# A change to a kernel

A Trainium2 kernel in raw Bass. Each change is traced through the code before it is run; then its result is given, and at the end why.

## The inputs

From the reference program:

~~~python
kernel_name = 'mk_sandwich_d1_jaxref_r8_a56e11'
_drawn_inputs = setup_inputs
def setup_inputs(seed: int=0):
    np.random.seed(seed)
    _w = jnp.asarray
    def _L0_attn_setup():
        import jax, jax.numpy as jnp
        import numpy as np
        DIM = 128
        BATCH = 4
        SEQ = 512
        key = jax.random.key(seed)
        ks = jax.random.split(key, 5)
        s = 1.0 / np.sqrt(DIM)
        x = jax.random.normal(ks[0], (BATCH, SEQ, DIM), dtype=jnp.float32)
        W_in = jax.random.uniform(ks[1], (DIM, DIM), jnp.float32, -s, s)
        b_in = jax.random.uniform(ks[2], (DIM,), jnp.float32, -s, s)
        W_out = jax.random.uniform(ks[3], (DIM, DIM), jnp.float32, -s, s)
        b_out = jax.random.uniform(ks[4], (DIM,), jnp.float32, -s, s)
        decay = jnp.float32(0.25)
        mix = jnp.float32(0.5)
        return {'x': x, 'W_in': W_in, 'b_in': b_in, 'W_out': W_out, 'b_out': b_out, 'decay': decay, 'mix': mix}
    _L0_attn_in = _L0_attn_setup()
    def _L0_ffn_setup():
        import jax, jax.numpy as jnp
        import numpy as np
        E = 8
        TOPK = 2
        D = 128
        F = 512
        B, S = (2, 64)
        def _gmm(x, W, expert_onehot):
            return jnp.einsum('te,td,edf->tf', expert_onehot, x, W)
        key = jax.random.key(seed)
        k1, k2, k3, k4, k5 = jax.random.split(key, 5)
        scale_d = 1.0 / np.sqrt(D)
        scale_f = 1.0 / np.sqrt(F)
        return {'inputs': jax.random.normal(k1, (B, S, D), jnp.float32), 'gate_kernel': jax.random.normal(k2, (D, E), jnp.float32) * scale_d, 'w0': jax.random.normal(k3, (E, D, F), jnp.float32) * scale_d, 'w1': jax.random.normal(k4, (E, D, F), jnp.float32) * scale_d, 'wo': jax.random.normal(k5, (E, F, D), jnp.float32) * scale_f}
    _L0_ffn_in = _L0_ffn_setup()
    _d = {'L0_attn_x': _L0_attn_in['x'], 'L0_attn_W_in': _L0_attn_in['W_in'], 'L0_attn_b_in': _L0_attn_in['b_in'], 'L0_attn_W_out': _L0_attn_in['W_out'], 'L0_attn_b_out': _L0_attn_in['b_out'], 'L0_attn_decay': _L0_attn_in['decay'], 'L0_attn_mix': _L0_attn_in['mix'], 'L0_ffn_gate_kernel': _L0_ffn_in['gate_kernel'], 'L0_ffn_w0': _L0_ffn_in['w0'], 'L0_ffn_w1': _L0_ffn_in['w1'], 'L0_ffn_wo': _L0_ffn_in['wo']}
    _x0 = _d['L0_attn_x']
    _d['L0_attn_x'] = jax.random.normal(jax.random.fold_in(jax.random.key(seed), 1), (8, 512, 128), dtype=_x0.dtype)
    del _x0
    return _d
def setup_inputs(seed=0):
    import zlib
    import numpy as np
    out = dict(_drawn_inputs(seed))
    spreads = {}
    factors = {}
    for name, (base, spread) in spreads.items():
        noise = np.random.default_rng([zlib.crc32(name.encode()), seed]).standard_normal(out[name].shape)
        drawn = base * np.exp(spread * noise) if base else spread * noise
        out[name] = jnp.asarray(drawn.astype(out[name].dtype))
    for name, factor in factors.items():
        out[name] = (out[name] * factor).astype(out[name].dtype)
    return out
~~~

## The kernel

This version passes the check below. Parts that the changes do not touch are left out, as marked.

~~~python
from contextlib import ExitStack
import concourse.bass as bass
from concourse import mybir
F32 = mybir.dt.float32
F32R = mybir.dt.float32r
BF16 = mybir.dt.bfloat16
I32 = mybir.dt.int32
U32 = mybir.dt.uint32
ALU = mybir.AluOpType
ACT = mybir.ActivationFunctionType
AX = mybir.AxisListType
P = 128
B, S, D = 8, 512, 128
E, F, K = 8, 512, 2
T = B * S
G = S // P
FC = F // P
EPS = 1e-5
REGION = T + P
ROW = D + 3
TILES = T * K // P + E - 1
SPARE = TILES - T * K // P
NO_PAIR = 2 * K * T
WCOLS = E * F
W_CHUNKS = WCOLS // D
BIAS_ROWS = 96
STEP = 8
PHASES = B - 1
EARLY_TILES = STEP * 3 // 2 - (E - 1)
FULL_TILES = STEP * (PHASES - 1)
LAST_TILES = TILES - FULL_TILES
FIRST_OLD_TILES = FULL_TILES + STEP
OLD_TILES = FULL_TILES + STEP + E - 1
CLASSES = 3
ROUNDS = range(PHASES - 1)
RING = 16
Y_SLOTS = 4
ROWS = 3
REST = 6
X_LOADS = 5
# ... lines 41 to 47 stand in the diff
                    gate_in, w0_in, w1_in, wo_in, out):
    ctx = ExitStack()
    with ctx:
        def sb(name, shape, dt=F32):
            return ctx.enter_context(nc.sbuf_tensor("sb_" + name, shape, dt))
        def sem(name):
            return ctx.enter_context(nc.semaphore(name))
        def pair(name, shape, dt=F32):
            return [sb(f"{name}{n}", shape, dt) for n in range(2)]
        expert_rows = nc.dram_tensor("expert_rows", [E * REGION + SPARE * P, ROW], F32)
        pair_rows = nc.dram_tensor("pair_rows", [T * K, D], F32)
        x = sb("x", [P, B * G, D])
        w_raw = sb("w_raw", [P, 3 * WCOLS])
        w_raw_chunks = w_raw[:].rearrange("p (c d) -> p c d", d=D)
        w_parts = sb("w_parts", [P, 2 * W_CHUNKS, 2, D], F32R)
        w_inT = sb("w_inT", [P, D])
        w_outT = sb("w_outT", [P, D])
        gate = sb("gate", [P, E])
        b_in = sb("b_in", [P, 1])
        b_rows = sb("b_rows", [BIAS_ROWS, D])
        b_part = [sb(f"b_part{n}", [BIAS_ROWS, D], BF16) for n in range(3)]
# ... lines 69 to 89 left out
        stats1, stats2, stats3 = (pair(f"stats{n}_", [P, G, 6]) for n in (1, 2, 3))
        mv1, mv2, mv3 = (pair(f"mv{n}_", [P, G, 2]) for n in (1, 2, 3))
        sd1, sd2, sd3 = (pair(f"sd{n}_", [P, G]) for n in (1, 2, 3))
        rs1, rs2, rs3 = (pair(f"rs{n}_", [P, G]) for n in (1, 2, 3))
# ... lines 94 to 97 left out
        nm1, nm3 = (pair(f"nm{n}_", [P, G]) for n in (1, 3))
# ... lines 99 to 106 left out
        top8 = pair("top8_", [P, G, 8])
        choice8 = pair("choice8_", [P, G, 8], U32)
        choice_f = pair("choice_f", [P, K, G])
        onehot = pair("onehot", [P, K, G, E], BF16)
        taken = pair("taken", [P, G + 1, E], BF16)
        rank_f = pair("rank_f", [P, G, E])
        place4 = pair("place4_", [P, K, G, E])
        place = [sb(f"place{n}", [P, K, G], I32) for n in range(ROWS)]
        count_i = pair("count_i", [P, E], I32)
# ... lines 116 to 125 left out
            ("avail_c", CLASSES * E), ("ends_c", CLASSES * E + 1)))
        clipped_c, take_c = (sb(n, [P, w]) for n, w in (
            ("clipped_c", 2 * E + 1), ("take_c", 2 * E)))
        second_class, third_class = (sb(n, [P, LAST_TILES]) for n in (
            "second_class", "third_class"))
        used = sb("used", [P, E + 1])
        avail = sb("avail", [P, E])
        ends = sb("ends", [P, E + 1])
        clipped = sb("clipped", [P, E + 1])
        take = sb("take", [P, E])
        skip = sb("skip", [P, E])
        past, past_skip = (sb(n, [P, LAST_TILES, CLASSES * E]) for n in ("past", "past_skip"))
        skipped = sb("skipped", [P, LAST_TILES])
        tile_expert = sb("tile_expert", [P, TILES])
        tile_chunk_i = sb("tile_chunk_i", [P, TILES], I32)
        tile_row_i = sb("tile_row_i", [P, TILES], I32)
        pad_start_i = sb("pad_start_i", [P, E], I32)
        taken_rows = sb("taken_rows", [P, RING, ROW])
        y_rows = [sb(f"y_rows{n}", [P, D]) for n in range(Y_SLOTS)]
        not_first = sb("not_first", [P, PAIRS])
        tanh_gap, signed = pair("tanh_gap", [P, PAIRS]), sb("signed", [P, PAIRS])
# ... lines 147 to 152 stand in the diff
        pair_cols = G * K * D
        pairs_in = [w_raw[:, 4 * F + n * pair_cols:4 * F + (n + 1) * pair_cols] for n in range(6)]
        pairs_in += [early[:, n * pair_cols:(n + 1) * pair_cols] for n in range(2)]
        def pairs_of(first, end):
            if first >= 6:
                return early[:, (first - 6) * pair_cols:(end - 6) * pair_cols]
            return w_raw[:, 4 * F + first * pair_cols:4 * F + end * pair_cols]
        def half_of_pairs(b, k):
            return pairs_in[b].rearrange("p (j k d) -> p j k d", k=K, d=D)[:, :, k, :]
        stats4 = sb("stats4", [P, B * G, 6])
        mv4 = sb("mv4", [P, B * G, 2])
        sd4, rs4, nm4 = (sb(n, [P, B * G]) for n in ("sd4", "rs4", "nm4"))
        bank = [ctx.enter_context(nc.psum_tensor(f"bank{n}", [P, 512], F32)) for n in range(8)]
        p_xeT, p_l1, p_l2, p_gatedT = bank[:4]
        p_y = bank[4:6]
        p_wT = bank[5]
        def p_first(b):
            return {1: bank[4], 2: bank[3]}.get(b, bank[6])
        def p_second(b):
            return bank[5] if b == 1 else bank[7]
        def before_in(bank_of, b):
            return max([n for n in range(b) if bank_of(n) is bank_of(b)], default=-1)
        s_x = [sem(f"x_in{n}") for n in range(X_LOADS)]
        s_small, s_bias_in = sem("small_in"), sem("bias_in")
        s_w_in = [sem("w0_in"), sem("w1_in"), sem("wo_in")]
        s_w_hi, s_w0_lo, s_w1_lo = sem("w_hi"), sem("w0_lo"), sem("w1_lo")
        s_pool_const, s_pool_step, s_const = sem("pool_const"), sem("pool_step"), sem("const")
        s_wT_ps, s_wT = sem("wT_ps"), sem("wT")
        s_apart = sem("waited_apart")
        names_a = ("stats1 mv1 sd1 rs1 xn1 xn1T_ps shifted mixed hidden_ps hidden states attn_ps "
                   "nm1 nm3 stats2 mv2 sd2 rs2 x1 nm2 stats3 mv3 sd3 rs3 xn2 "
                   "xn2T_ps xn2T gate_ps top8 choice choice_f onehot taken total "
                   "rank_ps rank place4 place count late2 late3 late_rs2 late_rs3")
        a = {n: sem("a_" + n) for n in names_a.split()}
# ... lines 187 to 192 stand in the diff
        names_c = ("xeT_ps x_hi x_lo l1_ps l2_ps silu gated gatedT_ps gatedT y_ps y not_first y_pair "
                   "tanh signed y_weight")
        c = {n: sem("c_" + n) for n in names_c.split()}
        s_rows_in = [sem(f"tile_in{n}") for n in range(RING)]
        s_y_sent = [sem(f"y_sent{n}") for n in range(Y_SLOTS)]
        names_d = "out_end m stats mv sd rs nm normed normed_here normed_end out x1"
        d = {n: sem("d_" + n) for n in names_d.split()}
        s_pairs_in = [sem(f"pairs_in{n}") for n in range(len(GROUPS))]
        s_half_in = [sem(f"half_in{n}") for n in range(2)]
        s_out = sem("out_written")
        def wait(eng, s, value):
            if value > 0:
                eng.wait_ge(s, value)
        def wait_apart(eng, s, value):
            eng.wait_ge(s, value).then_inc(s_apart, 1)
        EARLY_SENDS = 16 * K * G // 2
        def sent_by(b):
            return 16 * K * G * (b // ROWS + 1) - (EARLY_SENDS if b % ROWS == 1 else 0)
        def first_tile(p):
            return (0, EARLY_TILES)[p] if p < 2 else STEP * (p - 1)
        def tiles_of_phase(p):
            return range(first_tile(p), first_tile(p + 1) if p < PHASES else TILES)
        def w_split(n):
            size = 2 * W_CHUNKS // W_SPLITS
            return n * size, size
        def subtract_hi(eng, first, size):
            span = slice(first, first + size)
            return eng.tensor_tensor(w_parts[:, span, 1, :], w_raw_chunks[:, span],
                                     w_parts[:, span, 0, :].bitcast(F32), ALU.subtract)
        def low_span(n):
# ... lines 223 to 229 stand in the diff
            return half_of_pairs(n // G, 0)[:, n % G, :]
        def slots():
            for t in range(TILES + 5):
                yield t // STEP, t % STEP, t
        def is_tile(t):
            return 0 <= t < TILES
        def is_batch(b):
            return 0 <= b < B
        block = ctx.enter_context(nc.Block())
        @block.sync
        def _(sp):
            tokens = x_in.rearrange("b (j p) d -> p (b j) d", p=P)
            def load_x(n, first, end):
                sp.dma_start(x[:, first * G:end * G],
                             tokens[:, first * G:end * G]).then_inc(s_x[n], 16)
            def load_w(n, w):
                sp.dma_start(w_raw[:, n * WCOLS:(n + 1) * WCOLS].rearrange(
                    "p (e f) -> p e f", e=E), w.rearrange("e d f -> d e f")
                             ).then_inc(s_w_in[n], 16)
            load_x(0, 0, 1)
# ... lines 250 to 259 left out
            sp.dma_start(w_raw[:, 2 * WCOLS:].rearrange("p (e c n) -> p e c n", e=E, c=FC),
                         wo_in.rearrange("e (c p) n -> p e c n", p=P)).then_inc(s_w_in[2], 16)
            def load_tile(t):
                first = sp.value_load(tile_row_i[0:1, t:t + 1], min_val=0,
                                      max_val=E * REGION + (SPARE - 1) * P)
                sp.dma_start(taken_rows[:, t % RING, :],
                             expert_rows[bass.ds(first, P), :]).then_inc(s_rows_in[t % RING], 16)
            for p in range(PHASES + 1):
                if p == PHASES:
                    sp.wait_ge(a["count"], B)
                    for e in range(E):
                        first = sp.value_load(pad_start_i[0:1, e:e + 1], min_val=e * REGION,
                                              max_val=e * REGION + T)
                        sp.dma_start(expert_rows[bass.ds(first, P), :],
# ... lines 274 to 315 left out
            wait_sent(TILES)
# ... lines 317 to 331 left out
        def _(pool):
# ... lines 333 to 338 left out
            pool.affine_select(out=ident[:], in_=ident[:], compare_op=ALU.not_equal, fill=1.0,
                               base=0, pattern=[[-1, P]], channel_multiplier=1)
            pool.affine_select(out=before_b[:], in_=before_b[:], compare_op=ALU.is_gt, fill=0.0,
# ... lines 342 to 352 left out
            def late_power(k, late, b, mv, sd, rs):
                pool.wait_ge(a[f"mv{k}"], b + 1)
                pool.tensor_tensor(sd[:], mv[:, :, 1], eps[:].broadcast_to([P, G]),
                                   ALU.add).then_inc(a[f"late{k}"], 1)
                pool.wait_ge(a[f"late{k}"], late + 1)
                pool.tensor_tensor(rs[:], sd[:], minus_half[:].broadcast_to([P, G]),
                                   ALU.pow).then_inc(a[f"late_rs{k}"], 1)
# ... lines 360 to 368 left out
            def send_row(b, n):
                if not is_batch(b):
# ... lines 371 to 373 left out
                    wait_apart(pool, a["place"], b + 1)
                pool.indirect_dma_start(
                    expert_rows[:, :],
                    bass.IndirectOffsetOnAxis(ap=place[b % ROWS][:, k, j:j + 1], axis=0),
                    row[b % ROWS][:, j, :], None).then_inc(
                        s_early_sent if b == 1 and j < G // 2 else s_sent[b % ROWS], 16)
            def send_y(t):
                if not is_tile(t):
                    return
                slot, group = t % Y_SLOTS, t // PAIRS
                if t % PAIRS == 0:
                    wait_apart(pool, c["y_pair"], group + 1)
                wait_apart(pool, c["y"], t + 1)
                pool.indirect_dma_start(
                    pair_rows[:, :],
                    bass.IndirectOffsetOnAxis(
                        ap=y_pair[group % 2][:, t % PAIRS:t % PAIRS + 1], axis=0),
                    y_rows[slot][:], None, bounds_check=T * K - 1,
                    oob_is_err=False).then_inc(s_y_sent[slot], 16)
            def a_slot(k, s):
                b1, b2, sent = k + 4, k + 3, k + 2
# ... lines 395 to 403 stand in the diff
            def one_over_sd(g, first, end):
                pool.wait_ge(d["mv"], end)
                pool.tensor_tensor(
                    sd4[:, first * G:end * G], mv4[:, first * G:end * G, 1],
                    eps[:].broadcast_to([P, (end - first) * G]), ALU.add).then_inc(d["sd"], 1)
                pool.wait_ge(d["sd"], g + 1)
                pool.tensor_tensor(
                    rs4[:, first * G:end * G], sd4[:, first * G:end * G],
                    minus_half[:].broadcast_to([P, (end - first) * G]),
                    ALU.pow).then_inc(d["rs"], 1)
            for n in range(W_SPLITS // 2):
                pool.wait_ge(s_w_hi, n + 1)
                first, size = w_split(n)
                subtract_hi(pool, first, size // 2)
                subtract_hi(pool, first + size // 2, size // 2).then_inc(s_w0_lo, 1)
# ... lines 419 to 424 stand in the diff
                a_slot(k, s)
                send_y(t - 4)
                if t == FIRST_OLD_TILES + 9:
                    one_over_sd(0, *SD_GROUPS[0])
                elif t == FIRST_OLD_TILES + 11:
                    one_over_sd(1, *SD_GROUPS[1])
                elif t == FIRST_OLD_TILES + 13:
                    one_over_sd(2, *SD_GROUPS[2])
            one_over_sd(3, *SD_GROUPS[3])
        @block.scalar
        def _(act):
            for to, of in ((decay, decay_in), (mix, mix_in)):
                act.dma_start(to[:], of.rearrange("(o n) -> o n", o=1).broadcast_to(
                    [P, 1])).then_inc(s_small, 16)
            act.dma_start(w_in, w_in_in).then_inc(s_small, 16)
            act.dma_start(w_out, w_out_in).then_inc(s_small, 16)
            act.dma_start(b_in[:], b_in_in.rearrange("(p o) -> p o", o=1)).then_inc(s_small, 16)
            act.wait_ge(s_const, 1)
            act.activation(unused[:], eps[:], ACT.Sqrt)
            def root(k, b, mv, sd):
# ... lines 445 to 461 left out
            def shift(b):
# ... lines 463 to 465 left out
                act.activation(shifted[b % 2][:, 1:S], p_first(b)[:, 0:S - 1], ACT.Copy,
# ... lines 467 to 471 left out
            def normalise3(b, first, end):
                n, to = b % 2, row[b % ROWS]
                if first == 0:
# ... lines 475 to 478 left out
                    act.activation(to[:, :, D], token2_f[:, b * G:(b + 1) * G], ACT.Copy)
# ... lines 480 to 485 left out
            def turned(b):
                act.wait_ge(a["xn2T_ps"], b + 1)
                act.activation(xn2T[b % 2], p_second(b)[:], ACT.Copy).then_inc(a["xn2T"], 1)
            def round_w(n):
# ... lines 490 to 492 left out
                act.activation(w_parts[:, first:first + size, 0, :],
                               w_raw_chunks[:, first:first + size],
                               ACT.Copy).then_inc(s_w_hi, 1)
            def take_low(n):
                act.wait_ge(s_low_ps, n + 1)
                act.activation(w_parts[:, low_span(n), 1, :],
                               low_bank(n)[:].rearrange("p (c d) -> p c d", d=D),
                               ACT.Copy).then_inc(s_w1_lo, 1)
            def a_slot(k, s, part):
                b1, b2 = k + 4, k + 3
                if part == 0:
                    if s == 2 and is_batch(b1):
                        shift(b1)
                    elif s == 4 and is_batch(b1):
                        relu(b1)
                    elif s == 5 and is_batch(b2):
                        turned(b2)
                    elif s == 6 and is_batch(b1 + 1):
                        normalise1(b1 + 1, 1, 2)
                elif part == 1:
                    if s == 3 and is_batch(b2):
                        normalise3(b2, 0, 1)
                    elif s == 4 and is_batch(b2):
                        normalise3(b2, 3, 4)
                    elif s == 6 and is_batch(b1 + 1):
                        normalise1(b1 + 1, 2, 3)
                else:
                    if s == 3 and is_batch(b2):
                        normalise3(b2, 1, 3)
                    elif s == 5 and is_batch(b1 + 1):
                        normalise1(b1 + 1, 0, 1)
                    elif s == 6 and is_batch(b1 + 1):
                        normalise1(b1 + 1, 3, 4)
            def first_part(t):
# ... lines 527 to 532 stand in the diff
                    act.activation(silu[t % 2][:], p_l1[:], ACT.Silu).then_inc(c["silu"], 1)
            def gated_turned(t):
                if is_tile(t):
                    act.wait_ge(c["gatedT_ps"], t + 1)
                    act.activation(gatedT[t % 2][:], p_gatedT[:],
                                   ACT.Copy).then_inc(c["gatedT"], 1)
            def take_y(t):
                if is_tile(t):
                    act.wait_ge(c["y_ps"], t + 1)
                    wait(act, s_y_sent[t % Y_SLOTS], 16 * (t // Y_SLOTS))
                    group = t // PAIRS
                    if t % PAIRS == 0:
                        wait_apart(act, c["y_weight"], group + 1)
                    act.activation(y_rows[t % Y_SLOTS][:], p_y[t % 2][:, 0:D], ACT.Copy,
                                   scale=y_weight[group % 2][:, t % PAIRS:t % PAIRS + 1]
                                   ).then_inc(c["y"], 1)
            def tanh_of_gaps(t):
                if not is_tile(t) or (t % PAIRS != PAIRS - 1 and t != TILES - 1):
                    return
                first, group = t - t % PAIRS, t // PAIRS
                n, ring = t + 1 - first, first % RING
# ... lines 554 to 583 left out
            root(2, 0, mv2, sd2)
            relu(1)
            act.wait_ge(s_pool_const, 1)
            act.activation(minus_ident[:], ident[:], ACT.Copy, scale=-1.0).then_inc(s_minus, 1)
# ... lines 588 to 594 left out
            root(2, 1, mv2, sd2)
            round_w(3)
            relu(2)
            root(3, 1, mv3, sd3)
            normalise3(1, 0, G)
            round_w(4)
            turned(1)
            root(1, 3, mv1, sd1)
            root(1, 4, mv1, sd1)
            root(2, 2, mv2, sd2)
            round_w(5)
            round_w(6)
            normalise1(3, 0, G)
            round_w(7)
            take_low(0)
            shift(3)
            root(3, 2, mv3, sd3)
            normalise3(2, 0, G)
            root(1, 5, mv1, sd1)
            turned(2)
            take_low(1)
# ... lines 616 to 622 stand in the diff
                tanh_of_gaps(t)
                a_slot(k, s, 0)
                gate_curve(t - 1)
                a_slot(k, s, 1)
                gated_turned(t - 2)
                a_slot(k, s, 2)
                if t == FIRST_OLD_TILES + 11:
                    normalise4(0, 0, 0, 2)
                elif t == FIRST_OLD_TILES + 12:
                    normalise4(0, 0, 2, G)
                elif t == FIRST_OLD_TILES + 13:
                    normalise4(0, 1, 0, 2)
                elif t == FIRST_OLD_TILES + 14:
                    normalise4(0, 1, 2, G)
            normalise4(1, 2, 0, G)
            normalise4(1, 3, 0, G)
            normalise4(2, 4, 0, G)
            act.activation(unused[:], eps[:], ACT.Sqrt)
            root_last()
            normalise_last()
        @block.vector
        def _(dve):
# ... lines 645 to 687 left out
            def mean_var(k, b, mv, of):
                wait_apart(dve, a[f"stats{k}"], b + 1)
                for j in range(G):
                    last = dve.bn_aggr(mv[b % 2][:, j, :], of[b % 2][:, j, :])
                last.then_inc(a[f"mv{k}"], 1)
# ... lines 693 to 739 left out
            def sums2(b):
                wait_apart(dve, a["attn_ps"], b + 1)
                for j in range(G):
                    last = dve.bn_stats(stats2[b % 2][:, j, :],
                                        p_first(b)[:, j * D:(j + 1) * D])
                last.then_inc(a["stats2"], 1)
            def residual(b):
                inverse(2, b, ROOT2, sd2, rs2)
                for j in range(G):
                    last = dve.scalar_tensor_tensor(
                        out=x_tile(b, j), in0=p_first(b)[:, j * D:(j + 1) * D],
                        scalar=rs2[b % 2][:, j:j + 1], in1=x_tile(b, j), op0=ALU.mult,
                        op1=ALU.add)
                last.then_inc(a["x1"], 1)
                minus_mean_over_sd(nm2[:, b * G:(b + 1) * G], b, mv2, rs2).then_inc(a["nm2"], 1)
            def add_nm2(b):
# ... lines 756 to 758 left out
                dve.tensor_tensor(x[:, b * G:(b + 1) * G], x[:, b * G:(b + 1) * G],
                                  nm2[:, b * G:(b + 1) * G, None].broadcast_to([P, G, D]),
                                  ALU.add).then_inc(d["x1"], 1)
            def sums3(b):
                wait_apart(dve, a["x1"], b + 1)
# ... lines 764 to 766 left out
            def offset3(b):
                inverse(3, b, ROOT3, sd3, rs3)
# ... lines 769 to 873 left out
            def rows_skipped(p):
# ... lines 875 to 878 left out
                dve.tensor_scalar(tile_chunk_i[:, tiles.start:tiles.stop],
                                  tile_expert[:, tiles.start:tiles.stop], float(E - 1),
                                  float(FC), ALU.min, ALU.mult)
# ... lines 882 to 954 left out
            def class_rows(classes, p):
# ... lines 956 to 965 left out
                dve.tensor_scalar(tile_chunk_i[:, tiles.start:tiles.stop], experts,
                                  float(E - 1), float(FC), ALU.min, ALU.mult)
# ... lines 968 to 1003 left out
            def split_rest(first, end):
                for n in range(first, end):
                    start, size = w_split(W_SPLITS // 2 + n // 2)
                    dve.wait_ge(s_w_hi, W_SPLITS // 2 + n // 2 + 1)
                    last = subtract_hi(dve, start + n % 2 * size // 2, size // 2)
                if end == W_SPLITS:
                    last.then_inc(s_w1_lo, 1)
            def a_slot(k, s, part):
                b1, b2, p = k + 4, k + 3, k + 2
                has1, has2 = is_batch(b1), is_batch(b2)
# ... lines 1014 to 1024 left out
                        class_of_tiles(CLASSES, tiles_of_phase(p))
                    elif s == 2:
                        class_skipped(CLASSES, tiles_of_phase(p))
                        class_rows(CLASSES, p)
                    return
                if p == PHASES - 1:
                    if s == 0 and part == 0:
                        prior_bounds()
                    elif s == 1 and part == 1:
                        class_ends(2)
                    elif s == 2 and part == 0:
                        class_past(2, STEP)
                    elif s == 3 and part == 1:
                        class_of_tiles(2, tiles_of_phase(p))
                    elif s == 4 and part == 0:
                        class_skipped(2, tiles_of_phase(p))
                    elif s == 5 and part == 0:
                        class_rows(2, p)
                    elif s == 5:
                        use_prior_tiles()
                if s == 0 and part == 0:
# ... lines 1046 to 1059 stand in the diff
                    if has2:
                        mean_var(3, b2, mv3, stats3)
                    if table:
                        expert_ends(p)
                elif s == 2 and part == 0:
                    if table:
                        experts_past(p)
                elif s == 2:
                    if has1:
                        mix_rows(b1)
                elif s == 3 and part == 0:
                    if has2:
                        offset3(b2)
                elif s == 3:
                    if table:
                        experts_of_tiles(p)
                elif s == 4 and part == 0:
                    if table:
                        rows_skipped(p)
                elif s == 4:
                    if has1:
                        scan(b1)
                elif s == 5 and part == 0:
                    if table:
                        rows_of_tiles(p)
                elif s == 5:
                    if table:
                        use_tiles(p)
                elif s == 6 and part == 0:
                    if has2:
                        top(b2)
                elif s == 6:
                    if has2:
                        choose(b2)
                elif s == 7 and part == 0:
                    if has1:
                        sums2(b1)
                else:
                    if has1:
                        mean_var(2, b1, mv2, stats2)
                    if has2:
                        put(b2)
# ... lines 1102 to 1107 stand in the diff
                if is_tile(t):
                    dve.wait_ge(c["silu"], t + 1)
                    dve.wait_ge(c["l2_ps"], t + 1)
                    dve.tensor_tensor(gated[t % 2][:], p_l2[:], silu[t % 2][:],
                                      ALU.mult).then_inc(c["gated"], 1)
            def pairs_of_tiles(t):
                if not is_tile(t) or (t % PAIRS != PAIRS - 1 and t != TILES - 1):
                    return
                first, group = t - t % PAIRS, t // PAIRS
                n, ring = t + 1 - first, first % RING
                for old in range(first - 2 * PAIRS, first - PAIRS):
                    wait(dve, s_y_sent[old % Y_SLOTS], 16 * (old // Y_SLOTS + 1))
                dve.tensor_tensor(not_first[:, 0:n], taken_rows[:, ring:ring + n, D + 1],
                                  tile_expert[:, first:t + 1],
                                  ALU.not_equal).then_inc(c["not_first"], 1)
                dve.wait_ge(c["not_first"], group + 1)
                dve.tensor_tensor(y_pair[group % 2][:, 0:n], not_first[:, 0:n],
                                  taken_rows[:, ring:ring + n, D],
                                  ALU.add).then_inc(c["y_pair"], 1)
                dve.wait_ge(c["tanh"], group + 1)
                dve.scalar_tensor_tensor(
# ... lines 1129 to 1197 left out
            def start1(b):
                sums1(b)
                mean_var(1, b, mv1, stats1)
            def start2(b):
                sums2(b)
                mean_var(2, b, mv2, stats2)
            def start3(b):
                sums3(b)
                mean_var(3, b, mv3, stats3)
# ... lines 1207 to 1217 left out
            residual(0)
# ... lines 1219 to 1223 left out
            residual(1)
            top(0)
            choose(0)
            sums3(1)
            put(0)
            mean_var(3, 1, mv3, stats3)
            scan(2)
            offset3(1)
            start1(3)
            start1(4)
            start2(2)
            offset1(3)
            residual(2)
            top(1)
            choose(1)
            sums3(2)
            put(1)
            mean_var(3, 2, mv3, stats3)
            offset1(4)
            mix_rows(3)
            offset3(2)
            start1(5)
            table_start(0)
# ... lines 1247 to 1262 stand in the diff
                    table_end(1)
                elif t == 4:
                    use_tiles(1)
                    table_start(2)
                elif t == 5:
                    table_end(2)
                elif t == 6:
                    use_tiles(2)
                if k in ROUNDS:
                    a_slot(k, s, 0)
                times_gate_curve(t - 1)
                pairs_of_tiles(t)
                if k in ROUNDS:
                    a_slot(k, s, 1)
                if t == STEP - 2:
                    rest_sums(0, G)
                elif t == STEP - 1:
                    rest_sums(G, 2 * G)
                elif t == STEP:
                    rest_mean_var()
# ... lines 1283 to 1344 left out
        def _(pe):
# ... lines 1346 to 1350 left out
            def turn1(b):
                pe.wait_ge(a["xn1"], b + 1)
                wait(pe, a["x1"], before_in(p_first, b) + 1)
# ... lines 1354 to 1403 left out
                              taken[n][:, j:j + 1, :].broadcast_to([P, G - 1 - j, E]),
                              start=False, stop=False)
                pe.matmul(p_rank[:, 0:G * E], ones_b[:],
                          taken[n][:, G:G + 1, :].broadcast_to([P, G, E]), start=False,
                          stop=True).then_inc(a["rank_ps"], 1)
            def a_slot(k, s, part):
                b1, b2 = k + 4, k + 3
                if part == 0:
                    if s == 5 and is_batch(b1):
                        times_w_out(b1)
                    elif s == 7 and is_batch(b2):
                        ranks(b2)
                else:
                    if s == 1 and is_batch(b1):
                        turn1(b1)
                    elif s == 3 and is_batch(b1):
                        times_w_in(b1)
                    elif s == 4 and is_batch(b2):
                        turn2(b2)
                    elif s == 5 and is_batch(b2):
                        times_gate(b2)
# ... lines 1425 to 1430 stand in the diff
                w_hi, w_lo = (w_parts[:, bass.ds(first_chunk, FC), part, :] for part in (0, 1))
                pe.matmul(to, x_hi, w_hi, start=True, stop=False)
                pe.matmul(to, x_lo, w_hi, start=False, stop=False)
                return pe.matmul(to, x_hi, w_lo, start=False, stop=True)
            chunks = {}
            def chunk_of(t):
                if is_tile(t):
                    for p in range(PHASES + 1):
                        if t == first_tile(p):
                            pe.wait_ge(s_table, p + 1)
                    chunks[t] = pe.value_load(tile_chunk_i[0:1, t:t + 1], min_val=0,
                                              max_val=(E - 1) * FC)
            def two_layers(t):
                if not is_tile(t):
                    return
                if t == 0:
                    pe.wait_ge(s_w_hi, W_SPLITS)
                    pe.wait_ge(s_w0_lo, W_SPLITS // 2)
                n = t % 2
# ... lines 1450 to 1456 stand in the diff
            def turn_gated(t):
                if not is_tile(t):
                    return
                pe.wait_ge(c["gated"], t + 1)
                wait(pe, c["gatedT"], t)
                if t == 0:
                    pe.wait_ge(a["x1"], 3)
                for n in range(FC):
                    last = pe.transpose(p_gatedT[:, n * P:(n + 1) * P],
                                        gated[t % 2][:, n * P:(n + 1) * P], ident[:])
                last.then_inc(c["gatedT_ps"], 1)
            def last_layer(t):
                if not is_tile(t):
                    return
                if t == 0:
                    pe.wait_ge(s_w_in[2], 16)
                    pe.wait_ge(a["x1"], 2)
                elif t == 1:
                    pe.wait_ge(a["count"], 2)
                pe.wait_ge(c["gatedT"], t + 1)
                wait(pe, c["y"], t - 1)
                for n in range(FC):
                    wo = w_raw_chunks[:, bass.ds(chunks[t] + (2 * W_CHUNKS + n), 1), :]
                    last = pe.matmul(p_y[t % 2][:, 0:D], gatedT[t % 2][:, n * P:(n + 1) * P],
                                     wo.rearrange("p o d -> p (o d)"), start=(n == 0),
                                     stop=(n == FC - 1))
                last.then_inc(c["y_ps"], 1)
            def fill(bank, n):
                for _ in range(n):
                    pe.matmul(bank[:], ones_b[:], ones_b[:, None, :].broadcast_to([P, FC, P]),
                              start=True, stop=True)
            def low_part(n):
                pe.wait_ge(s_minus, 1)
                pe.wait_ge(s_w_hi, W_SPLITS // 2 + n // 2 + 1)
                pe.matmul(low_bank(n)[:], ident[:], w_raw_chunks[:, low_span(n)], start=True,
                          stop=False)
                pe.matmul(low_bank(n)[:], minus_ident[:], w_parts[:, low_span(n), 0, :],
                          start=False, stop=True).then_inc(s_low_ps, 1)
            turn_w()
            turn1(0)
            times_w_in(0)
            turn1(1)
            times_w_out(0)
            times_w_in(1)
            turn1(2)
            times_w_out(1)
            turn2(0)
            times_gate(0)
            times_w_in(2)
            ranks(0)
            times_w_out(2)
            turn2(1)
            times_gate(1)
            low_part(0)
            ranks(1)
            turn1(3)
            low_part(1)
            times_w_in(3)
            turn2(2)
# ... lines 1516 to 1522 stand in the diff
                    pe.wait_ge(c["x_lo"], t)
# ... lines 1524 to 1542 stand in the diff
        "L0_ffn_wo"]
def kernel(**inputs):
    import numpy as np
    import concourse.bacc as bacc
    from concourse import mybir as _mybir
    from concourse.bass_utils import run_bass_kernel_spmd
    nc = bacc.Bacc("TRN2", target_bir_lowering=False, num_devices=1)
    arrays, args = {}, []
    for name in _INS:
        array = np.ascontiguousarray(inputs[name]).reshape(np.shape(inputs[name]) or (1,))
        arrays["in_" + name] = array
        args.append(nc.dram_tensor("in_" + name, array.shape, _mybir.dt.from_np(array.dtype),
                                   kind="ExternalInput").ap())
    out = nc.dram_tensor("out_dram", (B, S, D), F32, kind="ExternalOutput").ap()
    sandwich_kernel(nc, *args, out)
    r = run_bass_kernel_spmd(nc, [arrays], core_ids=[0])
    return r.results[0]["out_dram"]
~~~

## The check

Each version is built for the chip and then run in the instruction-level simulator with its race detector on. The run must end, and the outputs must be finite and agree with the reference within bounds. A version can fail by a data race, a semaphore race, a deadlock, NaN or inf, wrong values, a read of memory that it has not written, or a refusal by the build. The simulator fills memory that was never written with NaN and refuses most reads of bytes that still belong to an earlier tile.

## Change 1, to the kernel above

~~~diff
--- before.py
+++ after.py
@@ -41,7 +41,8 @@
 PAIRS = 4
 ROOT2, ROOT3 = 3, 3
 W_SPLITS = 8
-LOW_BY_PE = 3
+LOW_BY_PE = 2
+FULL_TILES_W1 = 1
 GROUPS = ((0, 2), (2, 4), (4, 6), (6, 7), (7, 8))
 SD_GROUPS = ((0, 2), (2, 4), (4, 6), (6, 7), (7, 8))
 def sandwich_kernel(nc, x_in, w_in_in, b_in_in, w_out_in, b_out_in, decay_in, mix_in,
@@ -147,6 +148,7 @@
         y_weight = pair("y_weight", [P, PAIRS])
         y_pair = pair("y_pair", [P, PAIRS], I32)
         x_hi, x_lo = pair("x_hi", [P, P], F32R), pair("x_lo", [P, P], F32R)
+        x_full = pair("x_full", [P, P])
         gatedT = pair("gatedT", [P, F])
         silu = [w_raw[:, n * F:(n + 1) * F] for n in (0, 1)]
         gated = [w_raw[:, n * F:(n + 1) * F] for n in (2, 3)]
@@ -187,6 +189,7 @@
         s_sent = [sem(f"rows_sent{n}") for n in range(ROWS)]
         rest = {n: sem("rest_" + n) for n in "stats mv sd rs nm".split()}
         s_minus, s_low_ps = sem("minus_ident"), sem("w1_lo_ps")
+        s_x_full = sem("x_full")
         s_early_sent = sem("early_rows_sent")
         s_spare, s_pads = sem("spare_rows"), sem("pads")
         s_b, s_table = sem("table_step"), sem("table")
@@ -223,7 +226,7 @@
             first, size = w_split(W_SPLITS // 2 + n // 2)
             return slice(first + n % 2 * size // 2, first + (n % 2 + 1) * size // 2)
         def low_bank(n):
-            return (bank[1], bank[2], bank[0])[n]
+            return (bank[1], bank[2])[n]
         def x_tile(b, j):
             return x[:, b * G + j, :]
         def sums(n):
@@ -395,9 +398,7 @@
                 if s < G:
                     send_row(sent, K * s)
                     send_row(sent, K * s + 1)
-                if s == 0 and b2 == ROOT2:
-                    late_power(2, 0, b2, mv2[b2 % 2], sd2[b2 % 2], rs2[b2 % 2])
-                elif s == 1 and is_batch(b2) and b2 >= ROOT3:
+                if s == 1 and is_batch(b2) and b2 >= ROOT3:
                     late_power(3, b2 - ROOT3, b2, mv3[b2 % 2], sd3[b2 % 2], rs3[b2 % 2])
                 elif s == 7 and is_batch(b1) and b1 >= ROOT2:
                     late_power(2, b1 - ROOT2, b1, mv2[b1 % 2], sd2[b1 % 2], rs2[b1 % 2])
@@ -419,6 +420,7 @@
             for b in (0, 1):
                 for n in range(K * G):
                     send_row(b, n)
+            late_power(2, 0, ROOT2, mv2[ROOT2 % 2], sd2[ROOT2 % 2], rs2[ROOT2 % 2])
             for k, s, t in slots():
                 if t == STEP + 1:
                     rest_power()
@@ -527,6 +529,9 @@
                 if is_tile(t):
                     act.wait_ge(c["xeT_ps"], t + 1)
                     act.activation(x_hi[t % 2][:], p_xeT[:, 0:P], ACT.Copy).then_inc(c["x_hi"], 1)
+                    if t < FULL_TILES_W1:
+                        act.activation(x_full[t % 2][:], p_xeT[:, 0:P],
+                                       ACT.Copy).then_inc(s_x_full, 1)
             def gate_curve(t):
                 if is_tile(t):
                     act.wait_ge(c["l1_ps"], t + 1)
@@ -616,7 +621,6 @@
             relu(3)
             act.activation(unused[:], eps[:], ACT.Silu)
             normalise1(4, 0, G)
-            take_low(2)
             for k, s, t in slots():
                 first_part(t)
                 take_y(t - 4)
@@ -1046,14 +1050,11 @@
                     if table:
                         full_tiles(p)
                 elif s == 0 and k == 0:
-                    sums2(b2)
-                    mean_var(2, b2, mv2, stats2)
+                    residual(b2)
                 elif s == 0:
                     if has2:
                         residual(b2)
                 elif s == 1 and part == 0:
-                    if k == 0:
-                        residual(b2)
                     if has2:
                         sums3(b2)
                 elif s == 1:
@@ -1102,6 +1103,8 @@
             def rest_part(t):
                 if is_tile(t):
                     dve.wait_ge(c["x_hi"], t + 1)
+                    if t < FULL_TILES_W1:
+                        dve.wait_ge(s_x_full, t + 1)
                     dve.tensor_tensor(x_lo[t % 2][:], p_xeT[:, 0:P], x_hi[t % 2][:].bitcast(F32),
                                       ALU.subtract).then_inc(c["x_lo"], 1)
             def times_gate_curve(t):
@@ -1247,16 +1250,17 @@
             table_end(0)
             use_tiles(0)
             scan(3)
-            split_rest(LOW_BY_PE, 4)
             top(2)
             choose(2)
-            split_rest(4, 6)
+            start2(3)
             put(2)
             offset1(5)
             for k, s, t in slots():
                 rest_part(t)
                 if t == 0:
-                    split_rest(6, 8)
+                    split_rest(LOW_BY_PE, 4)
+                elif t == 1:
+                    split_rest(4, 8)
                 elif t == 2:
                     table_start(1)
                 elif t == 3:
@@ -1425,6 +1429,8 @@
             def turn_tile(t):
                 if is_tile(t):
                     pe.wait_ge(s_rows_in[t % RING], 16 * (t // RING + 1))
+                    if 0 < t <= FULL_TILES_W1:
+                        pe.wait_ge(s_x_full, t)
                     pe.transpose(p_xeT[:, 0:P], taken_rows[:, t % RING, 0:D],
                                  ident[:]).then_inc(c["xeT_ps"], 1)
             def layer(to, x_hi, x_lo, first_chunk):
@@ -1450,7 +1456,13 @@
                 wait(pe, c["silu"], t)
                 layer(p_l1[:], x_hi[n][:], x_lo[n][:], chunks[t]).then_inc(c["l1_ps"], 1)
                 wait(pe, c["gated"], t)
-                if t == 0:
+                if t < FULL_TILES_W1:
+                    pe.wait_ge(s_x_full, t + 1)
+                    pe.matmul(p_l2[:], x_full[n][:],
+                              w_raw_chunks[:, bass.ds(chunks[t] + W_CHUNKS, FC), :],
+                              start=True, stop=True).then_inc(c["l2_ps"], 1)
+                    return
+                if t == FULL_TILES_W1:
                     pe.wait_ge(s_w1_lo, 1 + LOW_BY_PE)
                 layer(p_l2[:], x_hi[n][:], x_lo[n][:],
                       chunks[t] + W_CHUNKS).then_inc(c["l2_ps"], 1)
@@ -1516,7 +1528,6 @@
             times_gate(2)
             times_w_out(3)
             ranks(2)
-            low_part(2)
             pe.wait_ge(s_w1_lo, LOW_BY_PE)
             for k, s, t in slots():
                 if is_tile(t - 1):
@@ -1524,19 +1535,12 @@
                 turn_tile(t)
                 if t == 0:
                     pe.wait_ge(a["x1"], 3)
-                    fill(p_y[0], 3)
+                    fill(p_y[0], 2)
                 two_layers(t - 1)
                 a_slot(k, s, 0)
                 chunk_of(t)
-                if t == TILES:
-                    last_layer(t - 3)
-                    turn_gated(t - 2)
-                else:
-                    turn_gated(t - 2)
-                    last_layer(t - 3)
-                if t == 1:
-                    pe.wait_ge(a["x1"], 3)
-                    fill(p_gatedT, 3)
+                turn_gated(t - 2)
+                last_layer(t - 3)
                 a_slot(k, s, 1)
 _INS = ["L0_attn_x", "L0_attn_W_in", "L0_attn_b_in", "L0_attn_W_out", "L0_attn_b_out",
         "L0_attn_decay", "L0_attn_mix", "L0_ffn_gate_kernel", "L0_ffn_w0", "L0_ffn_w1",
~~~

### Trace

**Step 1. The hunks.**
1. `LOW_BY_PE` 3→2; new `FULL_TILES_W1 = 1`.
2. New SBUF pair `x_full`, [128,128] F32.
3. New semaphore `s_x_full`.
4. `low_bank` loses `bank[0]`.
5. Pool `a_slot` loses `late_power(2, 0, …)` at s=0.
6. That call moves ahead of the Pool slot loop.
7. ScalarE `first_part(0)` copies `p_xeT` (bank 0) into `x_full[0]` and increments `s_x_full`.
8. `take_low(2)` goes.
9. VectorE: `residual(3)` moves to k=0, s=0, part 0; `sums2(3)` and `mean_var(2,3)` leave the slot.
10. `rest_part(0)` waits on `s_x_full`.
11. `start2(3)` moves before the loop; `split_rest(2,4)` runs at t=0 and `split_rest(4,8)` at t=1.
12. `turn_tile(1)` waits on `s_x_full` ≥ 1.
13. Tile 0's second layer becomes one fp32 matmul reading `w_raw`; the `s_w1_lo` wait moves to tile 1.
14. `low_part(2)` goes.
15. `fill(p_y[0], 2)`; one order for `turn_gated` and `last_layer`; `fill(p_gatedT, 3)` and its wait go.

**Step 2. Constants.** WCOLS = 4096, W_CHUNKS = 32, TILES = 64+7 = 71, split size = 64/8 = 8 chunks. w0 is chunks 0–31, w1 is chunks 32–63. `silu[0]` is columns 0–511 (chunks 0–3), `silu[1]` chunks 4–7, `gated[0]` chunks 8–11, `gated[1]` chunks 12–15. All four alias w0 only.

**Step 3. `s_w1_lo` counts.** `take_low(0)` and `take_low(1)` give 2. `split_rest(4,8)` gives the third, since `end == W_SPLITS`. TensorE waits ≥2 before the loop, then ≥3 in `two_layers(1)`. Could the VectorE increment arrive before a `take_low` one and meet the ≥2 wait? `split_rest(4,8)` follows `rest_part(1)`, which waits `c["x_hi"]` ≥ 2. That needs `turn_tile(1)`, which lies after the ≥2 wait. So 2 means both `take_low` calls.

Coverage: `low_span(0)` is chunks 32–35 and `low_span(1)` is 36–39. `split_rest` n=2…7 covers 40–43 through 60–63. The single increment sits on the last subtract of a strict-FIFO VectorE queue, and the reader is on TensorE behind that wait.

**Step 4. Deadlock around tile 1.** TensorE slot 2 runs `two_layers(1)` and needs `s_w1_lo` = 3 from VectorE slot 1. That needs `x_hi` ≥ 2 (TensorE slot 1, ScalarE slot 1) and VectorE slot 0, including `residual(3)`. None of these depends on TensorE slot 2. `two_layers(0)` at slot 1 waits `s_x_full` ≥ 1, raised in ScalarE slot 0. No cycle forms.

**Step 5. Bank 0.** ScalarE now reads `p_xeT` twice for tile 0. VectorE's `rest_part(0)` waits both `c["x_hi"]` ≥ 1 and `s_x_full` ≥ 1, so the two engines never read the bank together. The Trainium skill, "PSUM — Partial Sum Buffer", counts such a read against a read as a collision. `turn_tile(1)` waits `c["x_lo"]` ≥ 1 and `s_x_full` ≥ 1 before overwriting. The removed n=2 pair took its own use of bank 0 away with it. `x_full[0]` is written whole before its only read, and `x_full[1]` is never used.

**Step 6. The new matmul's operands.** The stationary operand is F32 [128,128]. The moving operand is F32, 4×128 = 512 columns, filling one bank. The index `chunks[0] + 32` is at most 28+32 = 60, so chunks 60–63 stay inside w1. The stationary dtype is legal: `last_layer` and `low_part(n)` use F32 on both sides, and `last_layer` uses a register offset into `w_raw_chunks`. w1's landing is covered by `pe.wait_ge(s_w_hi, W_SPLITS)`, as the `round_w` copies read those chunks. Their own wait on `s_w_in[1]` is in lines left out. Bank 2 was last read by `take_low(1)`, closed by the ≥2 wait.

**Step 7. Does the dynamic read collide with `silu[0]`?** The first layer increments `c["l1_ps"]`, which releases `gate_curve(0)` to write chunks 0–3 of `w_raw`. The new matmul runs at the same time and reads `w_raw` with no wait on `silu`. Its possible range is chunks 32–63, bounded by `min_val=0`, `max_val=(E - 1) * FC` and the `+ W_CHUNKS` offset. The ranges are disjoint, so no bytes are shared.

**Step 8. `pairs_in` over w1.** `pairs_in[n]` starts at column 2048 + 1024n. So `pairs_in[2]` through `pairs_in[5]` cover columns 4096–8191, which is w1. The loads into them are in lines left out. `pair_rows` is filled by `send_y`, which follows `c["y"]`, which follows `last_layer`. That comes after both tile 0's matmul and the `s_w1_lo` = 3 wait on the TensorE queue. The later subtracts are therefore complete before tile 1's results exist.

**Step 9. Late subtracts against the aliases.** `split_rest(2,8)` reads chunks 40–63 of `w_raw`, while `silu` and `gated` write chunks 0–15. The w0 subtracts on Pool are closed by `pe.wait_ge(s_w0_lo, W_SPLITS // 2)`, which is unchanged. `two_layers(0)` now reads only w0 parts, through a slice of chunks 0–31 of `w_parts`, while VectorE writes chunks 40–63. These are disjoint too.

**Step 10. `start2(3)` and `late_power`.** `sums2(3)` waits `a["attn_ps"]` ≥ 4, raised by `times_w_out(3)`. That call precedes `ranks(2)` on TensorE, so it does not need `put(2)`, which now follows `start2(3)`. `times_gate(2)` precedes it, and `top(2)` needs only that. `stats2[1]` and `mv2[1]` were last used by batch 1.

Pool's `late_power` waits `a["mv2"]` ≥ 4 after the sends of batches 0 and 1. VectorE's pre-loop code up to `start2(3)` needs nothing from Pool's loop on the printed lines. Formerly the call came after `send_row(2, 0)` and `send_row(2, 1)`; these now follow it and wait `a["place"]` ≥ 3 themselves. The writes to `sd2[1]` and `rs2[1]` follow `mv2` = 4, which VectorE raises well after `residual(1)` read `rs2[1]`. The counts stay in order: late 0 here, then late 1 for b1=4 at s=7. `residual(3)` waits inside `inverse`, which is left out.

**Step 11. Bank 6.** `p_first(3)` is bank 6. `sums2(3)` reads it after `attn_ps`. The next TensorE write, `turn1(4)`, waits `a["x1"]` ≥ `before_in` + 1 = 4, raised by `residual(3)` in VectorE slot 0. The ScalarE reads `shift(3)` and `relu(3)` precede `times_w_out(3)` through the data chain.

**Step 12. Fills and ordering.** The removed fill's wait on `a["x1"]` ≥ 3 survives both at t=0 and in `turn_gated(0)`. At t=71, `turn_gated(69)` waits `gated` ≥ 70 and `gatedT` ≥ 69. `gated_turned(68)` ran in ScalarE slot 70. `last_layer(68)` waits `y` ≥ 67, from `take_y(66)` in slot 70. This is the pattern of every other slot, and both waits can be met.

**Step 13. Weighing.** No printed line leads to a fault, and a single fp32 product is no less exact than the three-term split. The riskiest new access is the matmul's dynamic read of `w_raw` while ScalarE writes `silu[0]` in the same tensor. It is closed by the offset in `bass.ds(chunks[t] + W_CHUNKS, FC)`, which keeps it in chunks 32–63. Next comes the second ScalarE read of bank 0, closed by `dve.wait_ge(s_x_full, t + 1)`. The version should pass; a race report is the likeliest alternative.

Verdict before the run: it passes the check (chance of passing: 72 in 100).

### Result

The version passed the check. It also gave the right result on a Trainium2 chip.

## Why change 1 passed

A near version failed with a data race:

~~~text
PsumBankConflict: PSUM bank conflict (core 0): DVE READ(bank0) and the earlier Activation READ(bank0) both use PSUM bank 0, partitions 0-31, and nothing orders them: the earlier instruction is Activation instruction #78 and engine DVE is only synchronized with Activation instructions through #77.
Prior Instruction I-2005 : ACT Activation out=[dt.float32@sb_x_full0_set:[[128, 128], [1, 128]]] in=[dt.float32@bank0_set:[[512, 128], [1, 128]], 0, 1, 0] func=ActivationFunctionType.Copy  update:S[x_full]++1
[cut]
~~~

From that version to this one:

~~~diff
--- before.py
+++ after.py
@@ -1104,4 +1104,6 @@
                 if is_tile(t):
                     dve.wait_ge(c["x_hi"], t + 1)
+                    if t < FULL_TILES_W1:
+                        dve.wait_ge(s_x_full, t + 1)
                     dve.tensor_tensor(x_lo[t % 2][:], p_xeT[:, 0:P], x_hi[t % 2][:].bitcast(F32),
                                       ALU.subtract).then_inc(c["x_lo"], 1)
~~~

The weakest place is bank 0 during tile 0. The change adds a second ScalarE read of `p_xeT`, the copy into `x_full[0]`, issued after the copy that increments `c["x_hi"]`. VectorE's `rest_part(0)` reads the same bank. In the kernel before the change, `dve.wait_ge(c["x_hi"], t + 1)` was enough, because that copy was ScalarE's only read of the bank for the tile. With the added copy, that wait covers the first read and not the second.

The deciding rule is in the Trainium skill, "PSUM — Partial Sum Buffer": two engines on one bank × quadrant at once collide, a ScalarE read against a VectorE read included, and colliding readers mostly get wrong data. The message agrees with the page.

The near version lacked `dve.wait_ge(s_x_full, t + 1)`. Its message names I-2005, the Activation from `bank0` into `sb_x_full0` that updates `x_full`, as instruction #78, with DVE synchronized only through #77, likely the `x_hi` copy. The DVE instruction is cut; it is likely the subtract in `rest_part(0)`. The added wait holds that subtract until the `x_full` copy completes.

The next TensorE write, `turn_tile(1)`, waits `c["x_lo"]` ≥ 1 and `s_x_full` ≥ 1. The chip run of this version was right; the near version on a chip: not run.

The trace in hindsight. Step 5 decided it: it found the second ScalarE read of bank 0 and closed it with `dve.wait_ge(s_x_full, t + 1)`. Step 13 ranked that access second, behind the dynamic read of `w_raw`, although it is the one the near version broke.

Step 1 holds one false detail: item 9 puts `residual(3)` in part 0, but `elif s == 0 and k == 0:` follows `if s == 0 and part == 0:`, so the call runs in part 1 of that slot. No later step rests on the part.

Steps 6, 8, 10 and 11 rested on left-out lines: the wait in `round_w`, the loads into `pairs_in`, `inverse`, and the chain through `times_w_out`. Step 13's remark on fp32 exactness was a guess.

The result settles that the build accepts the fp32 matmul, that the race detector does not flag its read of chunks 32–63 against `silu[0]`, that no wait cycle forms, and that the values stay within bounds.

To carry over. When a change adds a ScalarE read of a PSUM bank after the instruction that carries the existing increment, check that VectorE's read of that bank is ordered against the new read too, as reads by two engines on one bank × quadrant at once collide.
